# A change to a kernel

A Trainium2 kernel in raw Bass. Each change is traced through the code before it is run; then its result is given, and at the end why.

## The inputs

From the reference program:

~~~python
kernel_name = 'mk_gnn_preln_d1_gnn_r8_cac31f'
_drawn_inputs = setup_inputs
def setup_inputs(seed: int=0):
    np.random.seed(seed)
    _w = jnp.asarray
    def _rec_inputs():
        import jax
        import jax.numpy as jnp
        _gk = jax.random.key(seed)
        x = -0.0003713 + 1 * jax.random.normal(jax.random.fold_in(_gk, 1), (6250, 128), jnp.float32)
        _s = jax.random.randint(jax.random.fold_in(_gk, 2), (50000,), 0, 6250, jnp.int32)
        _d = jax.random.randint(jax.random.fold_in(_gk, 3), (50000,), 0, 6250, jnp.int32)
        _loop = jnp.arange(6250, dtype=jnp.int32)
        src = jnp.concatenate([_s, _d, _loop])
        dst = jnp.concatenate([_d, _s, _loop])
        _o = jnp.argsort(dst, stable=True)
        src = src[_o]
        dst = dst[_o]
        edge_type_8 = jax.random.randint(jax.random.fold_in(_gk, 12), (106250,), 0, 8, jnp.int32)
        return (x, src, dst, edge_type_8)
    x, src, dst, edge_type_8 = _rec_inputs()
    def _L0_gnn_setup():
        import jax, jax.numpy as jnp
        import numpy as np
        N_NODES = 12500
        N_EDGES = 75000
        DIM = 128
        NUM_RELS = 8
        key = jax.random.key(seed)
        k_x, k_ei, k_et, k_w, k_root = jax.random.split(key, 5)
        x = jax.random.normal(k_x, (N_NODES, DIM), dtype=jnp.float32)
        edge_index = jax.random.randint(k_ei, (2, N_EDGES), 0, N_NODES, dtype=jnp.int64)
        edge_type = jax.random.randint(k_et, (N_EDGES,), 0, NUM_RELS, dtype=jnp.int64)
        W = jax.random.normal(k_w, (NUM_RELS, DIM, DIM), dtype=jnp.float32) * 0.05
        W_root = jax.random.normal(k_root, (DIM, DIM), dtype=jnp.float32) * 0.05
        bias = jnp.zeros((DIM,), dtype=jnp.float32)
        return {'x': x, 'W': W, 'W_root': W_root, 'bias': bias, 'edge_index': edge_index, 'edge_type': edge_type}
    _L0_gnn_all = _L0_gnn_setup()
    _L0_gnn_in = {k: v for k, v in _L0_gnn_all.items() if k in ('W', 'W_root', 'bias')}
    del _L0_gnn_all
    return {'x': x, 'src': src, 'dst': dst, 'edge_type_8': edge_type_8, 'L0_gnn_W': _L0_gnn_in['W'], 'L0_gnn_W_root': _L0_gnn_in['W_root'], 'L0_gnn_bias': _L0_gnn_in['bias']}
def setup_inputs(seed=0):
    import zlib
    import numpy as np
    out = dict(_drawn_inputs(seed))
    spreads = {'L0_gnn_bias': (0.0, 0.1)}
    factors = {}
    for name, (base, spread) in spreads.items():
        noise = np.random.default_rng([zlib.crc32(name.encode()), seed]).standard_normal(out[name].shape)
        drawn = base * np.exp(spread * noise) if base else spread * noise
        out[name] = jnp.asarray(drawn.astype(out[name].dtype))
    for name, factor in factors.items():
        out[name] = (out[name] * factor).astype(out[name].dtype)
    return out
~~~

## The kernel

This version passes the check below. Parts that the changes do not touch are left out, as marked.

~~~python
from contextlib import ExitStack
from math import ceil, floor, sqrt
import numpy as np
import concourse.bass as bass
from concourse import mybir
P = 128
F = 128
R = 8
N = 6250
E = 106250
WHOLE = 48
SPARE = 5
RAW = P + SPARE
TILES = WHOLE + ceil((E - WHOLE * P) / RAW)
GT = 3
GROUPS = 5
IT = GT * GROUPS
BLK = 116
ITERS = ceil(TILES / IT)
BLOCKS = ceil(N / BLK)
LAG = 2
GALL = ceil(TILES / GT)
ENDG = (ITERS - 1) * GROUPS
LASTB = range(BLOCKS - LAG - 1, BLOCKS)
ENDB = LASTB[0] - 1
ENDI = ITERS - 2
EARLY = ENDI * GROUPS
LASTN = N - (BLOCKS - 1) * BLK
LC = N // P
REST = N - P * LC
REST_CUTS = (0, REST // 16 * 16, REST)
NORM_CUTS = [0, 4] + list(range(10, 47, 6)) + [LC + 1]
NORM_STEPS = len(NORM_CUTS) - 1
LOADS = 6
CH = BLOCKS // LOADS
BLK_CUTS = (0, BLK // 16 * 16, BLK)
RING = 5
LIVE = 4
SEG = BLK * R
RC = 126
RG = RC // GT
CHUNKS = ceil(TILES / RC)
ROWS_L = TILES - (CHUNKS - 1) * RC
PAD_DST = N
PAD_TYPE = 31
EPS = 1e-5
NODES_PER_TILE = N * RAW / E
FLAT = 6.0
def start_of(t):
    return t * P if t <= WHOLE else WHOLE * P + (t - WHOLE) * RAW
def window(j):
    a, b = j * NODES_PER_TILE, (j + 1) * NODES_PER_TILE
    spread = lambda nodes: FLAT * sqrt(nodes * N / E)
    return max(0, floor(a - spread(a))), ceil(b + 1 + spread(b))
EDGES_L = E - start_of(TILES - 1)
WINDOWS = [window(j) for j in range(GT)]
WINN = WINDOWS[-1][1]
WIN = WINN * R
OHW = max(b - a for a, b in WINDOWS) * R
SPAN = RING * BLK
TRASH = ceil(BLOCKS * SEG / P) * P
INV_STEPS = 3
ADDS = R + 1
VW = F + 4
XG = 8
AHEAD = LAG + 3
STATICS = LAG + 5
ZERO_CUTS = [0, 3200, 4800, 6400, 8000, 2 * R * (SPAN + WINN)]
ZERO_STEPS = len(ZERO_CUTS) - 1
H_STORES = 16 * (NORM_STEPS + len(REST_CUTS) - 1)
NODE_BITS = 13
NOWHERE = 1023
HOLE = float(NOWHERE << NODE_BITS)
LOOPS = 16
SLOTS = 32
ABOVE = 4096.0
LOOP_FLAG = 1024.0
PARTS = ((0, 1), (1, 2), (3, 2), (5, 2))
CHECKS = 4 * len(PARTS) + 5
RAW_TILES = ceil(E / P)
RAW_LAST = E - (RAW_TILES - 1) * P
assert WINN == 32 and BLOCKS == ITERS and GALL * GT == TILES and GALL == ENDG + 2 and CH * LOADS == BLOCKS
assert XG * GT > IT and XG <= 2 * GROUPS and N < 1 << NODE_BITS and WHOLE >= XG * GT and RC % GT == 0 and ROWS_L % GT == 0
def rgcn(nc, x, src, dst, etype, w, w_root, bias, out):
    f32, bf16, i32 = mybir.dt.float32, mybir.dt.bfloat16, mybir.dt.int32
    ALU, ACT, AX = mybir.AluOpType, mybir.ActivationFunctionType, mybir.AxisListType
    table = nc.dram_tensor("h_table", [N, F], f32, kind="Internal").ap()
    sums = nc.dram_tensor("segment_sums", [TRASH + P, VW], f32, kind="Internal").ap()
    with ExitStack() as ctx:
        def sb(name, shape, dt=f32):
            return ctx.enter_context(nc.sbuf_tensor(name, shape, dt))
        def pb(name, shape, dt=f32):
            return ctx.enter_context(nc.psum_tensor(name, shape, dt))
        def sem(name):
            return ctx.enter_context(nc.semaphore(name))
# ... lines 96 to 128 left out
        words_i = sb("words_i", [P, 2 * RC], i32)
        key_i = sb("key_i", [P, 2 * RC], i32)
        src_i = sb("src_i", [P, CHUNKS * RC], i32)
        key_f = sb("key_f", [P, CHUNKS * RC])
        loop_key = sb("loop_key", [GT * SLOTS, CHUNKS * RG])
        base = sb("base", [P, CHUNKS * RG])
        near = sb("near", [P, GALL])
        laps = sb("laps", [P, GALL])
        at_i = sb("at_i", [1, GALL], i32)
        idx = sb("idx", [P, IT], i32)
        hg = sb("hg", [P, 2 * IT, F])
        onehot = sb("onehot", [P, IT, OHW])
        loophot = sb("loophot", [GT * SLOTS, GROUPS, WIN], bf16)
        ring = sb("ring", [P, 2, R, SPAN + WINN])
        blk = sb("blk", [P, R, BLK])
        own_part = sb("own_part", [P, R, BLK])
        cnt_row = sb("cnt_row", [1, R, BLK])
        cnt = sb("cnt", [BLK, R])
        unflag = sb("unflag", [BLK, R])
        cnt1 = sb("cnt1", [BLK, R])
        inv = sb("inv", [BLK, R])
        h_own = sb("h_own", [P, F])
        hT = sb("hT", [P, BLK])
        even = sb("even", [BLK, F])
        w_sb = sb("w_sb", [P, R, F])
        wr_sb = sb("wr_sb", [P, F])
        bias_sb = sb("bias_sb", [1, F])
        ident = sb("ident", [P, P])
        ones = sb("ones", [P, P])
        ones_bf = sb("ones_bf", [P, P], bf16)
        flags_bf = sb("flags_bf", [GT * SLOTS, P], bf16)
# ... lines 160 to 183 left out
        g_x = sb("g_x", [P, F])
        g_out = sb("g_out", [P, F])
        g_h = sb("g_h", [P, VW])
        g_v = sb("g_v", [P, VW])
        g_key = sb("g_key", [P, P])
        g_eq = sb("g_eq", [P, P])
        g_low = sb("g_low", [P, P])
        g_before = sb("g_before", [P, P])
        g_col = sb("g_col", [P, 3])
        g_row = sb("g_row", [P, 1])
        g_s = hg[:, :, :].rearrange("p s f -> p (s f)")[:, 0:R * VW].rearrange("p (r v) -> p r v", r=R)
        g_c = sb("g_c", [P, R])
        acc = pb("acc", [P, GROUPS, 2, 256])
        fin = pb("fin", [P, 2, 512])
        zp = pb("zp", [P, 512])
        cntT = zp[0:BLK, P:P + R]
        ownT = zp[:, 256:256 + BLK]
        src0_in, consts_in = sem("src0_in"), sem("consts_in")
        edges_in = [sem("src_in"), sem("dst_in"), sem("type_in")]
        x_in = [sem(f"x_in{c}") for c in range(NORM_STEPS)]
        pads, ident_made, iota_made, laps_made, low_made, rows_made = (
            sem("pads"), sem("ident_made"), sem("iota_made"), sem("laps_made"), sem("low_made"), sem("rows_made"))
        eps_made, ones_made, zeros_made, ring_cleared, top_made = (
            sem("eps_made"), sem("ones_made"), sem("zeros_made"), sem("ring_cleared"), sem("top_made"))
        table_loaded = sem("table_loaded")
        stats_done, aggr_done, std_ready, rstd_done, norm_ready = (
            sem("stats_done"), sem("aggr_done"), sem("std_ready"), sem("rstd_done"), sem("norm_ready"))
        h_ready, h_stored = sem("h_ready"), sem("h_stored")
        t_stats_done, t_aggr_done, t_std_ready, t_rstd_done, t_norm_ready, t_h_ready = (
            sem("t_stats_done"), sem("t_aggr_done"), sem("t_std_ready"), sem("t_rstd_done"), sem("t_norm_ready"), sem("t_h_ready"))
        h_blocks_in, x_blocks_in = sem("h_blocks_in"), sem("x_blocks_in")
# ... lines 215 to 228 left out
        own_h, own_T, own_sb, own_part_made, blk_made = (
            sem("own_h"), sem("own_T"), sem("own_sb"), sem("own_part_made"), sem("blk_made"))
        cnt_T, cnt_sb, inv_step = sem("cnt_T"), sem("cnt_sb"), sem("inv_step")
        z_low, z_root, z_high = sem("z_low"), sem("z_root"), sem("z_high")
        term_added, y_ready, stored = sem("term_added"), sem("y_ready"), sem("stored")
# ... lines 234 to 242 left out
        block = ctx.enter_context(nc.Block())
        def static(i, value=0):
            return isinstance(i, int) and i == value
        def tiles_in(i, q):
            return GT if not isinstance(i, int) else max(0, min(GT, TILES - i * IT - q * GT))
        def block_of(i, lag):
            return i - lag if not isinstance(i, int) or 0 <= i - lag < BLOCKS else None
        def slot_at(i):
            return IT if isinstance(i, int) and i in (1, 3) else 0
        def uses_of(i):
            return (i // 2 + 1) if isinstance(i, int) and i < AHEAD - 1 else i - 1
        def from_x(i, q):
            return isinstance(i, int) and i * GROUPS + q < XG
        def part_at(i, q, step_i, step_q):
            if not isinstance(i, int) or q != step_q or not (i - step_i) % 2 or not 1 <= i - step_i <= 2 * len(PARTS) - 3:
                return None
            return (i - step_i + 1) // 2
        def terms_before(b):
            return (ADDS - 1) * b + (max(0, b - ENDB) if isinstance(b, int) else 0)
        def settled(eng):
            eng.sem_inc(passed, 1)
        def run_iterations(eng, iteration, end, before_loop=lambda: None):
            for i in range(0, STATICS):
                iteration(i)
            before_loop()
            with eng.Fori(STATICS, ENDI) as i:
                iteration(i)
            end()
# ... lines 271 to 282 left out
            def rows_of(v, t, rows, chunks, w, step=RAW):
                ap = [[step, rows], [1, w]] if chunks is None else [[step, rows], [RC * step, chunks], [1, w]]
                return bass.AP(v.tensor, start_of(t), ap)
            def chunks(a, v):
                w, done = RAW + (a == 1), edges_in[a]
                sp.dma_start(e_rows_i[0:WHOLE, a, 0, 0:w], rows_of(v, 0, WHOLE, None, w, P)).then_inc(done, 16)
                sp.dma_start(e_rows_i[WHOLE:RC, a, 0, 0:w], rows_of(v, WHOLE, RC - WHOLE, None, w)).then_inc(done, 16)
                sp.dma_start(e_rows_i[:, a, 1:CHUNKS - 1, 0:w], rows_of(v, RC, RC, CHUNKS - 2, w)).then_inc(done, 16)
                sp.dma_start(e_rows_i[0:ROWS_L - 1, a, CHUNKS - 1, 0:w],
                             rows_of(v, RC * (CHUNKS - 1), ROWS_L - 1, None, w)).then_inc(done, 16)
                sp.dma_start(e_rows_i[ROWS_L - 1:ROWS_L, a, CHUNKS - 1, 0:EDGES_L],
                             rows_of(v, TILES - 1, 1, None, EDGES_L)).then_inc(done, 16)
            x_rows = x[0:P * LC, :].rearrange("(p c) f -> p c f", c=LC)
            table_rows = table[0:P * LC, :].rearrange("(p c) f -> p c f", c=LC)
            def load_x(k):
                at = slice(NORM_CUTS[k], min(NORM_CUTS[k + 1], LC))
                sp.dma_start(x_all[:, at, :], x_rows[:, at, :]).then_inc(x_in[k], 16)
                if k == NORM_STEPS - 1:
                    for a, e in zip(REST_CUTS[:-1], REST_CUTS[1:]):
                        sp.dma_start(x_all[a:e, LC, :], x[P * LC + a:P * LC + e, :]).then_inc(x_in[k], 16)
# ... lines 303 to 332 left out
            def store(b, n):
                sp.wait_ge(y_ready, b + 1)
                sp.dma_start(out[bass.ds(b * BLK, n), :],
                             x_all[0:n, bass.ds(b, 1), :].rearrange("p a f -> p (a f)")).then_inc(stored, 16)
# ... lines 337 to 345 left out
                def edges(t, n, before):
                    if before is not None:
                        sp.wait_ge(g_added, before)
                    for to, v in ((g_src, src), (g_dst, dst), (g_typ, etype)):
                        sp.dma_start(to[0:n, :], v[bass.ds(t * P, n)].rearrange("(e a) -> e a", a=1)).then_inc(g_edges, 16)
# ... lines 351 to 356 left out
                def block_io(b, n, before):
                    if before is not None:
                        sp.wait_ge(g_stored, before)
                    sp.dma_start(g_s[0:n, :, :], sums[bass.ds(b * SEG, n * R), :]
                                 .rearrange("(n r) c -> n r c", r=R)).then_inc(g_sums_in, 16)
                    sp.dma_start(g_x[0:n, :], x[bass.ds(b * BLK, n), :]).then_inc(g_in, 16)
                    sp.wait_ge(g_y, b + 1)
                    sp.dma_start(out[bass.ds(b * BLK, n), :], g_out[0:n, :]).then_inc(g_stored, 16)
# ... lines 365 to 371 left out
        def _(pool):
# ... lines 373 to 391 left out
            nc.gpsimd.memset(ones_bf[:, :], 1.0).then_inc(ones_made, 1)
            nc.gpsimd.memset(flags_bf[:, :], LOOP_FLAG).then_inc(ones_made, 1)
            def first_gathers(i):
                for j in range(IT):
# ... lines 396 to 404 left out
                    nc.gpsimd.indirect_dma_start(
                        out=hg[:, slot, :], out_offset=None, in_=x if from_x(i, j // GT) else table,
                        in_offset=bass.IndirectOffsetOnAxis(ap=src_i[:, t:t + 1], axis=0)).then_inc(gathered[slot], 16)
            def gathers(i, n):
                for j in range(n):
                    if j % GT == 0:
                        pool.wait_ge(idx_ready, (i - AHEAD + 1) * GROUPS + j // GT + 1)
                        settled(pool)
                    nc.gpsimd.indirect_dma_start(
                        out=hg[:, j, :], out_offset=None, in_=table,
                        in_offset=bass.IndirectOffsetOnAxis(ap=idx[:, j:j + 1], axis=0)).then_inc(gathered[j], 16)
# ... lines 416 to 424 left out
            with pool.If(general):
# ... lines 426 to 432 left out
                with pool.Fori(0, RAW_TILES) as t:
# ... lines 434 to 440 left out
                    nc.gpsimd.indirect_dma_start(
                        out=sums, out_offset=bass.IndirectOffsetOnAxis(ap=g_put[:, :], axis=0),
                        in_=g_v[:, :], in_offset=None, compute_op=ALU.add).then_inc(g_added, 16)
        @block.scalar
        def _(act):
# ... lines 446 to 448 left out
            def deviations(k):
                at = slice(NORM_CUTS[k], NORM_CUTS[k + 1])
                act.wait_ge(aggr_done, k + 1)
                nc.scalar.activation(std[:, at], mv[:, at, 1], ACT.Sqrt, bias=eps[:, :]).then_inc(std_ready, 1)
            def tile_deviations(q):
                at = slice(q * GT, (q + 1) * GT)
                act.wait_ge(t_aggr_done, q + 1)
                nc.scalar.activation(t_std[:, at], t_mv[:, at, 1], ACT.Sqrt, bias=eps[:, :]).then_inc(t_std_ready, 1)
            def typed_offsets(c):
                nc.scalar.activation(e_rows[:, 2, c, 0:RAW], e_rows_i[:, 2, c, 0:RAW], ACT.Identity,
                                     bias=minus_base[:, c:c + 1], scale=float(WINN)).then_inc(type_conv, 1)
# ... lines 460 to 481 left out
            def words_to_sbuf(part):
                c0, n = PARTS[part]
                act.wait_ge(words_T, part + 1)
                if part:
                    act.wait_ge(src_ready, part)
                nc.scalar.activation(words_i[:, 0:n * RC], wordsT[:, 0:n * RC], ACT.Identity,
                                     bias=hole[:, :]).then_inc(words_sb, 1)
            def keys_to_float(part):
                c0, n = PARTS[part]
                act.wait_ge(key_i_ready, part + 1)
                nc.scalar.activation(key_f[:, c0 * RC:(c0 + n) * RC], key_i[:, 0:n * RC], ACT.Copy).then_inc(key_ready, 1)
            words_to_sbuf(0)
            keys_to_float(0)
            def tile_h(q):
                act.wait_ge(t_norm_ready, q + 1)
                for t in range(q * GT, (q + 1) * GT):
                    nc.scalar.activation(hg[:, t, :], hg[:, t, :], ACT.Relu, bias=t_nmr[:, t:t + 1],
                                         scale=t_rstd[:, t:t + 1]).then_inc(t_h_ready, 1)
            def stage(g, q, ahead):
                act.wait_ge(group_summed, g + 1)
                settled(act)
                nc.scalar.activation(idx[:, q * GT:(q + 1) * GT], src_i[:, bass.ds((g + ahead) * GT, GT)],
                                     ACT.Copy).then_inc(idx_ready, 1)
            def own(b):
                if static(b):
                    act.wait_ge(h_blocks_in, 16 * (LOADS * (len(BLK_CUTS) - 1) + 1))
                else:
                    act.wait_ge(own_T, b)
                settled(act)
                nc.scalar.activation(h_own[0:BLK, :], h_all[0:BLK, bass.ds(b, 1), :].rearrange("p a f -> p (a f)"),
                                     ACT.Copy).then_inc(own_h, 1)
            def own_to_sbuf(b):
                act.wait_ge(own_T, b + 1)
                if not static(b):
                    act.wait_ge(z_root, b)
                    settled(act)
                    act.wait_ge(own_part_made, b)
                settled(act)
                nc.scalar.activation(hT[:, :], ownT, ACT.Copy).then_inc(own_sb, 1)
            def slot_of(b):
                return bass.ds((b % RING) * BLK, BLK)
            def take_counts(b, slot):
                act.wait_ge(summed, b + 1)
                if not static(b):
                    act.wait_ge(cnt_T, b)
                settled(act)
                nc.scalar.activation(cnt_row[:, :, :], ring[0:1, 1, :, slot], ACT.Copy).then_inc(cnt_taken, 1)
            def counts_to_sbuf(b):
                act.wait_ge(cnt_T, b + 1)
                if not static(b):
                    act.wait_ge(inv_step, INV_STEPS * b)
                settled(act)
                nc.scalar.activation(cnt[:, :], cntT, ACT.Copy).then_inc(cnt_sb, 1)
            def clear(b, slot, a):
                if a:
                    act.wait_ge(cnt_taken, b + 1)
                    settled(act)
                    act.wait_ge(own_part_made, b + 1)
                else:
                    act.wait_ge(blk_made, b + 1)
                settled(act)
                nc.scalar.activation(ring[:, a, :, slot], zeros[:, :].rearrange("p (r n) -> p r n", r=R),
                                     ACT.Copy).then_inc(slot_clear, 1)
            def iteration(i):
                b = block_of(i, LAG)
                slot = slot_of(b) if b is not None else None
                for q in range(GROUPS):
                    g = i * GROUPS + q
                    if from_x(i, q):
                        if g + 1 < XG:
                            tile_deviations(g + 1)
                        tile_h(g)
                    if static(i) and q == 1:
                        for c in range(1, CHUNKS):
                            typed_offsets(c)
# ... lines 557 to 591 left out
            def all_sources():
                act.wait_ge(src_ready, len(PARTS))
# ... lines 594 to 596 left out
            with act.If(general):
                def block_h(b, n):
# ... lines 599 to 603 left out
                    act.wait_ge(g_own_T, b + 1)
                    nc.scalar.activation(hT[:, 0:n], zp[:, 0:n], ACT.Copy).then_inc(g_own_sb, 1)
                    act.wait_ge(g_T, b + 1)
                    settled(act)
                    for r in range(R):
                        at = (r % (R // 2)) * BLK
                        nc.scalar.activation(blk[:, r, 0:n], fin[:, r // (R // 2), at:at + n], ACT.Copy).then_inc(g_means_sb, 1)
                block_h(0, BLK)
                with act.Fori(1, BLOCKS - 1) as b:
# ... lines 613 to 615 left out
        def _(dve):
# ... lines 617 to 620 left out
            def clear_ring(step):
                nc.vector.memset(ring_flat[:, ZERO_CUTS[step]:ZERO_CUTS[step + 1]], 0.0).then_inc(ring_cleared, 1)
# ... lines 623 to 627 left out
            def moments(k):
                dve.wait_ge(x_in[k], 16 * (len(REST_CUTS) if k == NORM_STEPS - 1 else 1))
                for c in range(NORM_CUTS[k], NORM_CUTS[k + 1]):
                    last = nc.vector.bn_stats(stats[:, c, :], x_all[:, c, :])
                last.then_inc(stats_done, 1)
                if k:
                    scales(k - 1)
                dve.wait_ge(stats_done, k + 1)
                for c in range(NORM_CUTS[k], NORM_CUTS[k + 1]):
                    last = nc.vector.bn_aggr(mv[:, c, :], stats[:, c, :])
                last.then_inc(aggr_done, 1)
            def scales(k):
                at = slice(NORM_CUTS[k], NORM_CUTS[k + 1])
                dve.wait_ge(std_ready, k + 1)
                nc.vector.reciprocal(rstd[:, at], std[:, at]).then_inc(rstd_done, 1)
                dve.wait_ge(rstd_done, k + 1)
                nc.vector.scalar_tensor_tensor(out=nmr[:, at], in0=mv[:, at, 0], scalar=-1.0,
                                               in1=rstd[:, at], op0=ALU.mult, op1=ALU.mult).then_inc(norm_ready, 1)
            def tile_moments(q):
                for t in range(q * GT, (q + 1) * GT):
                    dve.wait_ge(gathered[t], 16)
                    last = nc.vector.bn_stats(t_stats[:, t, :], hg[:, t, :])
                last.then_inc(t_stats_done, 1)
                dve.wait_ge(t_stats_done, q + 1)
                for t in range(q * GT, (q + 1) * GT):
                    last = nc.vector.bn_aggr(t_mv[:, t, :], t_stats[:, t, :])
                last.then_inc(t_aggr_done, 1)
            def tile_scales(q):
                at = slice(q * GT, (q + 1) * GT)
                dve.wait_ge(t_std_ready, q + 1)
                nc.vector.reciprocal(t_rstd[:, at], t_std[:, at]).then_inc(t_rstd_done, 1)
                dve.wait_ge(t_rstd_done, q + 1)
                nc.vector.scalar_tensor_tensor(out=t_nmr[:, at], in0=t_mv[:, at, 0], scalar=-1.0,
                                               in1=t_rstd[:, at], op0=ALU.mult, op1=ALU.mult).then_inc(t_norm_ready, 1)
            dst_of = e_rows[:, 1, :, :]
            def group_heads():
                dve.wait_ge(dst_conv, 1)
                dve.wait_ge(ident_made, 2)
                nc.vector.tensor_tensor(heads[:, :, :], heads_of[:, :, 0].unsqueeze(1).to_broadcast([RC, CHUNKS, RG]),
                                        dst_of[:, :, 0].unsqueeze(2).to_broadcast([RC, CHUNKS, RG]),
                                        ALU.mult).then_inc(heads_ready, 1)
                nc.vector.tensor_copy(lead[:, :, :], heads_of[:, :, 0].unsqueeze(2)
                                      .to_broadcast([RC, RG, GT])).then_inc(heads_ready, 1)
            def first_ranks():
                dve.wait_ge(rows_made, 1)
                nc.vector.tensor_scalar(off1[:, :], row_at[:, :], WHOLE - 0.5, 1000.0, ALU.is_lt, ALU.mult).then_inc(off_step, 1)
                nc.vector.tensor_scalar(off2[:, :], row_at[:, :], TILES - 1.5, 1000.0, ALU.is_gt, ALU.mult).then_inc(off_step, 1)
                dve.wait_ge(off_step, 2)
                nc.vector.scalar_tensor_tensor(out=off[:, :], in0=off1[:, :], scalar=1.0, in1=off2[:, :],
                                               op0=ALU.add, op1=ALU.add).then_inc(off_step, 1)
                dve.wait_ge(off_step, 3)
                nc.vector.tensor_tensor(rank_from[:, :], dst_of[:, :, 0], off[:, :], ALU.subtract).then_inc(off_step, 1)
                dve.wait_ge(off_step, 4)
            def group_bases():
                dve.wait_ge(base_T, 2)
                nc.vector.tensor_scalar(minus_base[:, :], leadT, -1.0, None, ALU.mult).then_inc(minus_base_ready, 1)
                nc.vector.tensor_copy(base[:, :], baseT).then_inc(base_ready, 1)
            steps = [0]
            def counted(instruction):
                steps[0] += 1
                return instruction.then_inc(prep_step, 1)
            def prep_done():
                dve.wait_ge(prep_step, steps[0])
            def run_ends(part):
                c0, n = PARTS[part]
                d = dst_of[:, c0:c0 + n, :]
                dve.wait_ge(type_conv, c0 + n)
                counted(nc.vector.tensor_tensor(ends[:, 0:n, :], d[:, :, 0:RAW], d[:, :, 1:RAW + 1], ALU.subtract))
                counted(nc.vector.tensor_tensor(near_key[:, 0:n, :], d[:, :, 0:RAW], e_rows[:, 2, c0:c0 + n, 0:RAW], ALU.add))
                prep_done()
                if part == 0:
                    counted(nc.vector.memset(ends[0:WHOLE, 0, P:RAW], 0.0))
                    prep_done()
# ... lines 701 to 717 left out
            def spare_into_hole(part, k):
                c0, n = PARTS[part]
                counted(nc.vector.scalar_tensor_tensor(
                    out=fill[:, k % 2, 0:n, :], in0=rank[:, 0:n, 0:P], scalar=-(k + 1.0),
                    in1=words[:, 0:n, P + k:P + k + 1].to_broadcast([RC, n, P]), op0=ALU.is_equal, op1=ALU.mult))
                prep_done()
                last = nc.vector.tensor_tensor(words[:, 0:n, 0:P], words[:, 0:n, 0:P], fill[:, k % 2, 0:n, :], ALU.add)
                if k == SPARE - 1:
                    last.then_inc(words_full, 1)
                else:
                    counted(last)
                    prep_done()
            def loop_tops(part):
                c0, n = PARTS[part]
                for k in range(n):
                    counted(nc.vector.max(out=top[:, c0 + k, 0:8], in_=loop_val[:, k, :]))
                prep_done()
                for k in range(n):
                    counted(nc.vector.match_replace(out=loop_rest[:, k, :], in_to_replace=top[:, c0 + k, 0:8],
                                                    in_values=loop_val[:, k, :], imm_value=0.0))
                prep_done()
                for k in range(n):
                    last = nc.vector.max(out=top[:, c0 + k, 8:LOOPS], in_=loop_rest[:, k, :])
                last.then_inc(top_full, 1)
# ... lines 742 to 755 left out
            def loop_keys(part):
                c0, n = PARTS[part]
                dve.wait_ge(loops_T, part + 1)
                nc.vector.tensor_scalar(loop_key[:, c0 * RG:(c0 + n) * RG], loopsT[:, 0:n * RG],
                                        -1.0, ABOVE, ALU.mult, ALU.add).then_inc(loop_key_ready, 1)
            check_steps = [0]
            def checked(instruction):
                check_steps[0] += 1
                return instruction.then_inc(check_step, 1)
            def checks_done():
                dve.wait_ge(check_step, check_steps[0])
            def loops_differ(part):
                c0, n = PARTS[part]
                checked(nc.vector.scalar_tensor_tensor(out=unequal[:, 0:n, :], in0=e_rows[:, 0, c0:c0 + n, 0:RAW], scalar=HOLE,
                                                       in1=dst_of[:, c0:c0 + n, 0:RAW], op0=ALU.add, op1=ALU.subtract))
                checks_done()
                checked(nc.vector.tensor_tensor(unequal[:, 0:n, :], unequal[:, 0:n, :], ends[:, 0:n, :], ALU.mult))
                checks_done()
            def extremes(part):
                c0, n = PARTS[part]
                for k, (v, op) in enumerate(((ends, ALU.max), (ends, ALU.min), (unequal, ALU.max), (unequal, ALU.min))):
                    checked(nc.vector.tensor_reduce(ext[0:RC, 4 * part + k:4 * part + k + 1], v[:, 0:n, :], AX.XY, op))
# ... lines 778 to 805 left out
            def windows_in_ring():
# ... lines 807 to 814 left out
                dve.wait_ge(near_step, 3)
                nc.vector.tensor_tensor(near[:, :], near[:, :], low[:, 0:GALL], ALU.add).then_inc(near_step, 1)
                dve.wait_ge(laps_made, 1)
                dve.wait_ge(near_step, 4)
                nc.vector.tensor_scalar(laps[:, :], near[:, :], laps_at[:, 0:1], None, ALU.is_ge).then_inc(laps_ready, 1)
            def places():
                dve.wait_ge(laps_T, 1)
                nc.vector.scalar_tensor_tensor(out=at_i[:, :], in0=lapsT, scalar=-float(SPAN), in1=near[0:1, :],
                                               op0=ALU.mult, op1=ALU.add).then_inc(at_ready, 1)
                dve.wait_ge(at_ready, 1)
                dve.wait_ge(ring_cleared, ZERO_STEPS)
            by_node = iota[:, :].rearrange("p (r n) -> p r n", r=R)
            def onehots(i, q, n, between):
                g = i * GROUPS + q
                if not static(i):
                    dve.wait_ge(group_summed, g - GROUPS + 1)
                for j in range(n):
                    t = q * GT + j
                    a, e = WINDOWS[j]
                    nc.vector.tensor_scalar(onehot[:, t, 0:(e - a) * R].rearrange("p (r n) -> p r n", r=R), by_node[:, :, a:e],
                                            key_f[:, bass.ds(i * IT + t, 1)], None,
                                            ALU.is_equal).then_inc(onehot_ready, 1)
                    if between:
                        between.pop(0)()
                nc.vector.tensor_scalar(loophot[:, q, :], iota[0:GT * SLOTS, :], loop_key[:, bass.ds(g, 1)], None,
                                        ALU.is_equal).then_inc(loophot_ready, 1)
            def add_group(g, q, n, cleared_slots):
                start = dve.value_load(at_i[0:1, bass.ds(g, 1)], min_val=0, max_val=SPAN - 1)
                at = bass.ds(start, WINN)
                if cleared_slots is not None:
                    dve.wait_ge(slot_clear, cleared_slots)
                if not static(g):
                    dve.wait_ge(group_added, g)
                dve.wait_ge(group_summed, g + 1)
                nc.vector.tensor_tensor(ring[:, :, :, at], ring[:, :, :, at],
                                        acc[:, q, :, :].rearrange("p a (r n) -> p a r n", r=R),
                                        ALU.add).then_inc(group_added, 1)
            def finish_sums(b, groups):
                dve.wait_ge(group_added, groups)
                def fold():
                    k = b // RING
                    nc.vector.tensor_tensor(ring[:, :, :, 0:WINN], ring[:, :, :, 0:WINN], ring[:, :, :, SPAN:],
                                            ALU.add).then_inc(fold_done, 1)
                    dve.wait_ge(fold_done, 2 * k + 1)
                    if isinstance(b, int) and b + RING >= BLOCKS:
                        return
                    nc.vector.memset(ring[:, :, :, SPAN:], 0.0).then_inc(fold_done, 1)
                    dve.wait_ge(fold_done, 2 * k + 2)
                    settled(dve)
                if not isinstance(b, int):
                    with dve.If((b % RING) == 0):
                        fold()
                elif b % RING == 0:
                    fold()
                dve.sem_inc(summed, 1)
            def make_block(b):
                slot = bass.ds((b % RING) * BLK, BLK)
                dve.wait_ge(own_sb, b + 1)
                settled(dve)
                nc.vector.scalar_tensor_tensor(out=own_part[:, :, :], in0=ring[:, 1, :, slot], scalar=LOOP_FLAG / 2,
                                               in1=hT[:, :].unsqueeze(1).to_broadcast([P, R, BLK]),
                                               op0=ALU.is_ge, op1=ALU.mult).then_inc(own_part_made, 1)
                if not static(b):
                    dve.wait_ge(z_high, b)
                    settled(dve)
                dve.wait_ge(own_part_made, b + 1)
                settled(dve)
                nc.vector.tensor_tensor(blk[:, :, :], ring[:, 0, :, slot], own_part[:, :, :], ALU.add).then_inc(blk_made, 1)
            def inverse_counts(b):
                def without_flag():
                    dve.wait_ge(cnt_sb, b + 1)
                    nc.vector.tensor_scalar(unflag[:, :], cnt[:, :], LOOP_FLAG / 2, 1.0 - LOOP_FLAG, ALU.is_ge,
                                            ALU.mult).then_inc(inv_step, 1)
                def at_least_one():
                    dve.wait_ge(inv_step, INV_STEPS * b + 1)
                    nc.vector.scalar_tensor_tensor(out=cnt1[:, :], in0=cnt[:, :], scalar=1.0, in1=unflag[:, :],
                                                   op0=ALU.max, op1=ALU.add).then_inc(inv_step, 1)
                def inverse():
                    if not static(b):
                        dve.wait_ge(y_ready, b)
                    dve.wait_ge(inv_step, INV_STEPS * b + 2)
                    settled(dve)
                    nc.vector.reciprocal(inv[:, :], cnt1[:, :]).then_inc(inv_step, 1)
                return [without_flag, at_least_one, inverse]
            def add_terms(b, terms):
                x_b = x_all[0:BLK, bass.ds(b, 1), :].rearrange("p a f -> p (a f)")
                def term(k):
                    def step():
                        done = y_ready if k == ADDS - 1 else term_added
                        if k == 0:
                            if static(b):
                                dve.wait_ge(x_blocks_in, 16 * (LOADS * (len(BLK_CUTS) - 1) + 1))
                            dve.wait_ge(z_root, b + 1)
                            nc.vector.tensor_tensor(x_b, zp[0:BLK, 0:F], x_b, ALU.add).then_inc(done, 1)
                            return
                        r = k - 1
                        if r == 0:
                            dve.wait_ge(z_low, b + 1)
                            dve.wait_ge(inv_step, INV_STEPS * (b + 1))
                        if r == R // 2:
                            dve.wait_ge(z_high, b + 1)
                        dve.wait_ge(term_added, terms_before(b) + k)
                        at = (r % (R // 2)) * F
                        nc.vector.scalar_tensor_tensor(out=x_b, in0=fin[0:BLK, r // (R // 2), at:at + F],
                                                       scalar=inv[:, r:r + 1], in1=x_b,
                                                       op0=ALU.mult, op1=ALU.add).then_inc(done, 1)
                    return step
                return [term(k) for k in terms]
# ... lines 923 to 1022 left out
            def in_turn(steps):
                for step in steps:
                    step()
            def add_last_terms(b):
                x_b = x_all[0:BLK, b, :]
                dve.wait_ge(z_root, b + 1)
                nc.vector.tensor_tensor(x_b, zp[0:BLK, 0:F], x_b, ALU.add).then_inc(term_added, 1)
                dve.wait_ge(z_low, b + 1)
                dve.wait_ge(inv_step, INV_STEPS * (b + 1))
                for r in range(R):
                    z = fin[0:BLK, r // (R // 2), (r % (R // 2)) * F:(r % (R // 2) + 1) * F]
                    if r == R // 2:
                        dve.wait_ge(z_high, b + 1)
                    if r == 0:
                        dve.wait_ge(y_ready, b)
                        nc.vector.tensor_scalar(even[:, :], z, inv[:, r:r + 1], None, ALU.mult).then_inc(term_added, 1)
                    else:
                        to = x_b if r % 2 else even[:, :]
                        dve.wait_ge(term_added, terms_before(b) + r)
                        nc.vector.scalar_tensor_tensor(out=to, in0=z, scalar=inv[:, r:r + 1], in1=to,
                                                       op0=ALU.mult, op1=ALU.add).then_inc(term_added, 1)
                dve.wait_ge(term_added, terms_before(b + 1))
                nc.vector.tensor_tensor(x_b, even[:, :], x_b, ALU.add).then_inc(y_ready, 1)
            def end():
                b1, b2, b3 = LASTB
                onehots(ENDI, 0, GT, [])
                add_group(EARLY - 2, 3, GT, None)
                onehots(ENDI, 1, GT, inverse_counts(ENDB - 1))
                add_group(EARLY - 1, 4, GT, None)
                finish_sums(ENDB, EARLY)
                finish_sums(b1, EARLY)
                onehots(ENDI, 2, GT, add_terms(ENDB - 1, range(0, 3)))
                add_group(EARLY, 0, GT, 2 * ENDB)
                make_block(ENDB)
                onehots(ENDI, 3, GT, add_terms(ENDB - 1, range(3, 6)))
                add_group(EARLY + 1, 1, GT, None)
                in_turn(add_terms(ENDB - 1, range(6, ADDS)))
                onehots(ENDI, 4, GT, inverse_counts(ENDB))
                for q in range(2):
                    onehots(ITERS - 1, q, GT, [])
                add_last_terms(ENDB)
                add_group(EARLY + 2, 2, GT, None)
                make_block(b1)
                add_group(EARLY + 3, 3, GT, None)
                in_turn(inverse_counts(b1))
                dve.wait_ge(bad_sum, 1)
                nc.vector.tensor_scalar(flag[:, :], badT, 1.0, None, ALU.min).then_inc(flag_ready, 1)
                add_last_terms(b1)
                add_group(EARLY + 4, 4, GT, None)
                finish_sums(b2, ENDG)
# ... lines 1073 to 1084 left out
            with dve.If(general):
                def chained(ins, k):
                    ins.then_inc(g_step, 1)
                    dve.wait_ge(g_step, k)
                    settled(dve)
# ... lines 1090 to 1092 left out
                TILE_STEPS = 6
                def edge_tile(t):
# ... lines 1095 to 1107 left out
                    key = g_seg[:, 0:1]
                    nc.vector.tensor_scalar(g_key[:, :], ones[:, :], key, None, ALU.mult).then_inc(g_keys, 1)
                    dve.wait_ge(g_spread, t + 1)
                    nc.vector.tensor_scalar(g_eq[:, :], fin[:, 0, 0:P], key, None, ALU.is_equal).then_inc(g_eq_ready, 1)
                    dve.wait_ge(g_eq_ready, t + 1)
                    chained(nc.vector.tensor_tensor(g_before[:, :], g_eq[:, :], g_low[:, :], ALU.mult), s0 + 2)
# ... lines 1114 to 1118 left out
                    nc.vector.scalar_tensor_tensor(out=g_put[:, :], in0=g_col[:, 1:2], scalar=g_col[:, 2:3],
                                                   in1=g_row[:, :], op0=ALU.mult, op1=ALU.add).then_inc(g_put_written, 1)
                    dve.wait_ge(g_put_written, t + 1)
                    dve.wait_ge(g_summed, t + 1)
                    settled(dve)
                    nc.vector.tensor_copy(g_v[:, :], fin[:, 1, 0:VW]).then_inc(g_put_ready, 1)
                edge_tile(0)
                with dve.Fori(1, RAW_TILES - 1) as t:
                    edge_tile(t)
                edge_tile(RAW_TILES - 1)
                def block_means(b, n, first_step):
                    dve.wait_ge(g_in, 16 * (b + 1))
                    dve.wait_ge(g_sums_in, 16 * (b + 1))
                    settled(dve)
                    chained(nc.vector.tensor_scalar(g_c[0:n, :], g_s[0:n, :, F], 1.0, None, ALU.max), first_step + 1)
                    chained(nc.vector.reciprocal(g_c[0:n, :], g_c[0:n, :]), first_step + 2)
                    for r in range(R):
                        last = nc.vector.tensor_scalar(g_s[0:n, r, 0:F], g_s[0:n, r, 0:F], g_c[0:n, r:r + 1], None, ALU.mult)
                    last.then_inc(g_means, 1)
                    dve.wait_ge(g_z, b + 1)
                    settled(dve)
                    nc.vector.tensor_tensor(g_out[0:n, :], zp[0:n, 0:F], g_x[0:n, :], ALU.add).then_inc(g_y, 1)
                steps_before = 2 + RAW_TILES * TILE_STEPS
                with dve.Fori(0, BLOCKS - 1) as b:
# ... lines 1143 to 1145 left out
        def _(pe):
# ... lines 1147 to 1155 left out
            def word_transposes(part):
                c0, n = PARTS[part]
                pe.wait_ge(words_full, part + 1)
                for k in range(n):
                    last = nc.tensor.transpose(wordsT[:, k * RC:(k + 1) * RC], words[:, k, 0:P], ident[0:RC, 0:RC])
                last.then_inc(words_T, 1)
            def loop_transposes(part):
                c0, n = PARTS[part]
                pe.wait_ge(top_full, part + 1)
                pe.wait_ge(words_sb, part + 1)
                for k in range(n):
                    for j in range(GT):
                        last = nc.tensor.matmul(loopsT[j * SLOTS:(j + 1) * SLOTS, k * RG:(k + 1) * RG],
                                                top[:, c0 + k, :], heads_of[:, :, j], start=True, stop=True,
                                                tile_position=(0, j * SLOTS))
                last.then_inc(loops_T, 1)
# ... lines 1172 to 1177 left out
            def count_laps():
                pe.wait_ge(laps_ready, 1)
                nc.tensor.matmul(lapsT, ones[:, 0:1], laps[:, :], start=True, stop=True).then_inc(laps_T, 1)
            def sums_of(i, q, n):
# ... lines 1182 to 1185 left out
                for j in range(n):
# ... lines 1187 to 1193 left out
                    else:
                        pe.wait_ge(gathered[slot], 16 * uses_of(i))
                    nc.tensor.matmul(both[:, 0, :, a:e], hg[:, slot, :], hot.rearrange("p (r n) -> p r n", r=R),
                                     start=(j == 0), stop=(j == n - 1), skip_group_check=True)
                    halves = hot.bitcast(bf16).rearrange("p (r n h) -> p r n h", r=R, h=2)[:, :, :, 1]
                    nc.tensor.matmul(both[:, 1, :, a:e], ones_bf[:, :], halves,
                                     start=False, stop=False, skip_group_check=True)
                pe.wait_ge(loophot_ready, g + 1)
                nc.tensor.matmul(acc[:, q, 1, :], flags_bf[:, :], loophot[:, q, :],
                                 start=False, stop=True, skip_group_check=True).then_inc(group_summed, 1)
            def own_transpose(b):
                pe.wait_ge(own_h, b + 1)
                if not static(b):
                    pe.wait_ge(term_added, terms_before(b - 1) + 1)
                nc.tensor.transpose(ownT, h_own[0:BLK, :], ident[0:BLK, 0:BLK]).then_inc(own_T, 1)
            def count_transposes(b):
                pe.wait_ge(cnt_taken, b + 1)
                pe.wait_ge(own_sb, b + 1)
                settled(pe)
                for r in range(R):
                    last = nc.tensor.transpose(cntT[:, r:r + 1], cnt_row[:, r, :], ident[0:1, 0:1])
                last.then_inc(cnt_T, 1)
            def relations(b, r0, r1, done):
                if r0 == 0:
                    pe.wait_ge(blk_made, b + 1)
                if not static(b) and r0 % (R // 2) == 0:
                    if r0 == 0:
                        pe.wait_ge(term_added, terms_before(b - 1) + R // 2 + 1)
                    else:
                        pe.wait_ge(y_ready, b)
                for r in range(r0, r1):
                    at = (r % (R // 2)) * F
                    last = nc.tensor.matmul(fin[0:BLK, r // (R // 2), at:at + F], blk[:, r, :], w_sb[:, r, :],
                                            start=True, stop=True)
                if done is not None:
                    last.then_inc(done, 1)
            def root(n, first_one):
                nc.tensor.matmul(zp[0:n, 0:F], hT[:, 0:n], wr_sb[:, :], start=first_one, stop=False)
                return nc.tensor.matmul(zp[0:n, 0:F], ones[0:1, 0:n], bias_sb[:, :], start=False, stop=True)
            def root_of(b):
                pe.wait_ge(cnt_sb, b + 1)
                root(BLK, True).then_inc(z_root, 1)
            def iteration(i):
                b, done = block_of(i, LAG), block_of(i, LAG + 1)
                for q in range(GROUPS):
# ... lines 1239 to 1268 left out
            def check_sum():
                pe.wait_ge(loop_key_ready, len(PARTS))
# ... lines 1271 to 1308 left out
            with pe.If(general):
                with pe.Fori(0, RAW_TILES) as t:
                    pe.wait_ge(g_keys, t + 1)
                    nc.tensor.matmul(fin[:, 0, 0:P], g_key[:, :], ident[:, :], start=True, stop=True).then_inc(g_spread, 1)
                    pe.wait_ge(g_eq_ready, t + 1)
                    pe.wait_ge(g_gathered, 16 * (t + 1))
                    nc.tensor.matmul(fin[:, 1, 0:VW], g_eq[:, :], g_h[:, :], start=True, stop=True).then_inc(g_summed, 1)
                def block_out(b, n):
                    pe.wait_ge(g_own, b + 1)
# ... lines 1318 to 1331 left out
_INS = ["x", "src", "dst", "edge_type_8", "L0_gnn_W", "L0_gnn_W_root", "L0_gnn_bias"]
def kernel(**inputs):
# ... lines 1334 to 1337 left out
    for name in _INS:
        a = np.ascontiguousarray(inputs[name])
        arrays[f"in_{name}"] = a
        args.append(nc.dram_tensor(f"in_{name}", a.shape, mybir.dt.from_np(a.dtype), kind="ExternalInput").ap())
    out = nc.dram_tensor("out_0", (N, F), mybir.dt.float32, kind="ExternalOutput").ap()
# ... lines 1343 to 1346 left out
~~~

## The check

Each version is built for the chip and then run in the instruction-level simulator with its race detector on. The run must end, and the outputs must be finite and agree with the reference within bounds. A version can fail by a data race, a semaphore race, a deadlock, NaN or inf, wrong values, a read of memory that it has not written, or a refusal by the build. The simulator fills memory that was never written with NaN and refuses most reads of bytes that still belong to an earlier tile.

## Change 1, to the kernel above

~~~diff
--- before.py
+++ after.py
@@ -141,7 +141,6 @@
         loophot = sb("loophot", [GT * SLOTS, GROUPS, WIN], bf16)
         ring = sb("ring", [P, 2, R, SPAN + WINN])
         blk = sb("blk", [P, R, BLK])
-        own_part = sb("own_part", [P, R, BLK])
         cnt_row = sb("cnt_row", [1, R, BLK])
         cnt = sb("cnt", [BLK, R])
         unflag = sb("unflag", [BLK, R])
@@ -196,6 +195,7 @@
         acc = pb("acc", [P, GROUPS, 2, 256])
         fin = pb("fin", [P, 2, 512])
         zp = pb("zp", [P, 512])
+        own_part = fin[:, 0, 0:R // 2 * BLK].rearrange("p (r n) -> p r n", r=R // 2)
         cntT = zp[0:BLK, P:P + R]
         ownT = zp[:, 256:256 + BLK]
         src0_in, consts_in = sem("src0_in"), sem("consts_in")
@@ -514,8 +514,6 @@
                 act.wait_ge(own_T, b + 1)
                 if not static(b):
                     act.wait_ge(z_root, b)
-                    settled(act)
-                    act.wait_ge(own_part_made, b)
                 settled(act)
                 nc.scalar.activation(hT[:, :], ownT, ACT.Copy).then_inc(own_sb, 1)
             def slot_of(b):
@@ -536,9 +534,9 @@
                 if a:
                     act.wait_ge(cnt_taken, b + 1)
                     settled(act)
-                    act.wait_ge(own_part_made, b + 1)
+                    act.wait_ge(own_part_made, 2 * b + 2)
                 else:
-                    act.wait_ge(blk_made, b + 1)
+                    act.wait_ge(blk_made, 2 * b + 2)
                 settled(act)
                 nc.scalar.activation(ring[:, a, :, slot], zeros[:, :].rearrange("p (r n) -> p r n", r=R),
                                      ACT.Copy).then_inc(slot_clear, 1)
@@ -869,17 +867,20 @@
                 dve.sem_inc(summed, 1)
             def make_block(b):
                 slot = bass.ds((b % RING) * BLK, BLK)
-                dve.wait_ge(own_sb, b + 1)
-                settled(dve)
-                nc.vector.scalar_tensor_tensor(out=own_part[:, :, :], in0=ring[:, 1, :, slot], scalar=LOOP_FLAG / 2,
-                                               in1=hT[:, :].unsqueeze(1).to_broadcast([P, R, BLK]),
-                                               op0=ALU.is_ge, op1=ALU.mult).then_inc(own_part_made, 1)
-                if not static(b):
-                    dve.wait_ge(z_high, b)
-                    settled(dve)
-                dve.wait_ge(own_part_made, b + 1)
-                settled(dve)
-                nc.vector.tensor_tensor(blk[:, :, :], ring[:, 0, :, slot], own_part[:, :, :], ALU.add).then_inc(blk_made, 1)
+                dve.wait_ge(own_T, b + 1)
+                for half, z_done in ((0, z_low), (1, z_high)):
+                    rs = slice(half * (R // 2), (half + 1) * (R // 2))
+                    if half == 0 and not static(b):
+                        dve.wait_ge(term_added, terms_before(b - 1) + R // 2 + 1)
+                    if half == 1:
+                        dve.wait_ge(blk_made, 2 * b + 1)
+                    nc.vector.scalar_tensor_tensor(out=own_part, in0=ring[:, 1, rs, slot], scalar=LOOP_FLAG / 2,
+                                                   in1=ownT.unsqueeze(1).to_broadcast([P, R // 2, BLK]),
+                                                   op0=ALU.is_ge, op1=ALU.mult).then_inc(own_part_made, 1)
+                    if not static(b):
+                        dve.wait_ge(z_done, b)
+                    dve.wait_ge(own_part_made, 2 * b + half + 1)
+                    nc.vector.tensor_tensor(blk[:, rs, :], ring[:, 0, rs, slot], own_part, ALU.add).then_inc(blk_made, 1)
             def inverse_counts(b):
                 def without_flag():
                     dve.wait_ge(cnt_sb, b + 1)
@@ -1209,18 +1210,16 @@
             def count_transposes(b):
                 pe.wait_ge(cnt_taken, b + 1)
                 pe.wait_ge(own_sb, b + 1)
+                pe.wait_ge(own_part_made, 2 * b + 2)
                 settled(pe)
                 for r in range(R):
                     last = nc.tensor.transpose(cntT[:, r:r + 1], cnt_row[:, r, :], ident[0:1, 0:1])
                 last.then_inc(cnt_T, 1)
             def relations(b, r0, r1, done):
                 if r0 == 0:
-                    pe.wait_ge(blk_made, b + 1)
-                if not static(b) and r0 % (R // 2) == 0:
-                    if r0 == 0:
-                        pe.wait_ge(term_added, terms_before(b - 1) + R // 2 + 1)
-                    else:
-                        pe.wait_ge(y_ready, b)
+                    pe.wait_ge(blk_made, 2 * b + 2)
+                if not static(b) and r0 == R // 2:
+                    pe.wait_ge(y_ready, b)
                 for r in range(r0, r1):
                     at = (r % (R // 2)) * F
                     last = nc.tensor.matmul(fin[0:BLK, r // (R // 2), at:at + F], blk[:, r, :], w_sb[:, r, :],
~~~

### Trace

1. Hunks in order.
   - `own_part` in SBUF is removed.
   - `own_part` becomes a view of `fin[:, 0, 0:464]`, shaped [128, 4, 116], in the first bank of `fin`.
   - `own_to_sbuf` drops its wait on `own_part_made` and one `settled`.
   - `clear` waits for `own_part_made` and `blk_made` at 2b+2.
   - `make_block` waits for `own_T`, reads `ownT` in `zp` instead of `hT`, and works in two halves of four relations. It has new waits on `term_added`, `z_low` and `z_high`.
   - `count_transposes` gains a wait on `own_part_made` at 2b+2.
   - `relations` waits for `blk_made` at 2b+2 and drops its `term_added` wait for r0 = 0.
   - No hunk touches `end`, `add_terms`, or the visible calls of `make_block`.

2. Shapes and operands. R // 2 * BLK = 464 fp32 = 1856 bytes, inside a 2 KiB bank. The first instruction has `ring` (SBUF) and `ownT` (PSUM) as tensor inputs. The second has `ring` and `own_part` (PSUM). The Trainium skill's PSUM page allows VectorE one PSUM tensor input, and each instruction has one. The output dtype is fp32. These operands are legal, and SBUF use only shrinks.

3. Counts. Each block now increments `own_part_made` and `blk_made` twice, so block b ends at 2b+2. Block 0 ends at 2 and block 50 at 102. `clear`, `relations` and `count_transposes` use 2b+2. Inside `make_block`, half 0 waits for 2b+1 of `own_part_made` and half 1 for 2b+2; half 1 first waits for `blk_made` at 2b+1. The numbers agree, and that last wait also keeps half 1 from overwriting `own_part` under half 0's add.

4. Is `hT` still protected after the lost wait in `own_to_sbuf`? Its old VectorE reader in `make_block` is gone. Its printed reader on the normal path is `root`, and `act.wait_ge(z_root, b)` covers the previous block's. That removal is sound.

5. Is `ownT` overwritten while VectorE still reads it? `own_transpose(b+1)` waits for `terms_before(b) + 1`, the root term of block b. That term waits for `z_root`, which follows `cnt_sb`, then `cnt_T`, then `count_transposes` with `pe.wait_ge(own_part_made, 2 * b + 2)`. The transpose is therefore ordered after both reads.

6. Do ScalarE and VectorE read `zp` together? `own_to_sbuf(b)` waits for `own_T` at b+1 and `make_block(b)` waits for the same value. No printed line orders the copy into `hT` against the two reads by `scalar_tensor_tensor`. The old code had VectorE wait for `own_sb` and read SBUF. The skill's PSUM page says that a ScalarE read with a VectorE read of one bank and quadrant collides on the chip. This is an open hazard, dependent on timing, and both accesses are reads; whether the check's detector counts it is not shown.

7. Is the first bank of `fin` free when half 0 writes it? `relations(b-1)` puts z for r = 0..3 there, and terms k = 1..4 of block b-1 read it. The new line is `dve.wait_ge(term_added, terms_before(b - 1) + R // 2 + 1)`, which asks for terms k = 0..4, five increments. As a guard of the bytes this is the right number. For b = 0 it is skipped; earlier uses of `fin` lie partly in left-out lines.

8. Who increments `term_added`, and can the wait be met at that place? In the printed lines, `add_terms` and `add_last_terms`, both on VectorE. `make_block` is also on VectorE, so it waits for its own engine's work. Such a wait can pass only if terms 0..4 of block b-1 stand earlier in VectorE's program. The old wait for that value stood in `relations`, on TensorE, where VectorE could go on and supply it.

9. The order in `end` is fully printed at the place that matters. BLOCKS = 54 and LASTB = 51..53, so ENDB = 50. The lines are:
   - `onehots(ENDI, 2, GT, add_terms(ENDB - 1, range(0, 3)))`
   - `add_group(EARLY, 0, GT, 2 * ENDB)`
   - `make_block(ENDB)`
   - `onehots(ENDI, 3, GT, add_terms(ENDB - 1, range(3, 6)))`

   So `make_block(50)` comes after terms 0, 1, 2 of block 49 and before terms 3, 4, 5.

10. Values. `terms_before(49)` = 8·49 + max(0, 49 − 50) = 392. Term k of block 49, for k > 0, itself waits for 392 + k, which confirms the count. After terms 0..2, `term_added` is 395. `make_block(50)` is not static, so it waits for 392 + 4 + 1 = 397. The missing two increments come from terms 3 and 4, which VectorE reaches only past this wait.

11. Could another engine supply the two? In the printed lines no other engine increments `term_added`. The value 392 + k asked by every term after term 0 fixes the count for the passing order, and an extra increment would break those guards. `between.pop(0)()` runs one step after each of the three one-hots, so exactly three terms are issued before `make_block`. VectorE stops for ever.

12. Do the others then end? `relations(50)` on TensorE needs `blk_made` at 102. It cannot proceed past that need, and the store of block 49 needs `y_ready` at 50, which comes from term 8. The run cannot end.

13. Earlier blocks. VectorE's `iteration` is left out, so its order is unknown. If it splits terms the same way, block 1 already stops: it asks for 0 + 5 with three done. Otherwise the stop is at block 50 at the latest.

14. Remaining places. `make_block(51)` follows `add_last_terms(50)`. It asks for `terms_before(50) + 5` = 405, and `add_last_terms(50)` brings the count to 409, so that call would pass. `z_low` and `z_high` at b are for block b-1 and come from TensorE without need of block b. `relations` for r0 = 4 keeps its `y_ready` wait. `add_terms` itself is consistent with the new use of `fin`, since `relations(b)` writes the bank only after `blk_made` at 2b+2.

15. Weighing. The self-wait of VectorE is certain on every schedule, by 397 against 395. The unordered reads of `zp` occur as early as block 0, but they are a read pair dependent on timing and may not be reported. The forecast is a hang of VectorE in `make_block`, with the bank conflict as the lesser possibility.

Verdict before the run: it deadlocks (chance of passing: 2 in 100).

### Result

The version failed with a data race.

~~~text
PsumBankConflict: PSUM bank conflict (core 0): Activation READ(zp) and the earlier DVE READ(zp) both use PSUM bank 7, partitions 0-31, and nothing orders them: the earlier instruction is DVE instruction #336 and engine Activation is only synchronized with DVE instructions through #325.
Prior Instruction I-1928 : DVE TensorScalarPtr wait:S[own_T]>=1 out=[dt.float32@fin_set:[[1024, 128], [1, 464]]] in=[dt.float32@ring_set+4896:[[9792, 128], [612, 4], [1, 116]], 512, dt.float32@zp_set+256:[[512, 128], [0, 4], [1, 116]]] op0=AluOpType.is_ge reverse0=False op1=AluOpType.mult reverse1=False apply_transpose=False is_tensor_scalar_addr=False is_scalar_tensor_tensor=True is_tensor_tensor_scan=False negate_second_output=False  update:S[own_part_made]++1
Current Instruction I-821 : ACT Activation out=[dt.float32@hT_set:[[116, 128], [1, 116]]] in=[dt.float32@zp_set+256:[[512, 128], [1, 116]], 0, 1, 0] func=ActivationFunctionType.Copy  update:S[own_sb]++1
~~~

## Trying a fix

Step 6 found the reported fault: I-821, the ScalarE copy in `own_to_sbuf`, and I-1928, `make_block`'s `scalar_tensor_tensor`, both read `ownT` in bank 7 after `own_T` alone. Reading `hT` after `own_sb` again removes the second reader, so `count_transposes` needs no `own_part_made`, and `own_to_sbuf` must again protect `hT`. Steps 8 to 10 found a second fault, 397 against 395. Moving calls in `end` would not mend a left-out `iteration` that likely has the same order. After terms 0..2, columns 0..255 of the first bank of `fin` are free, and two relations take 2 * 116 = 232. A pair at a time therefore needs only `terms_before(b - 1) + 3`, which is 395. Terms 3 and 4 still read columns 256..511, so `relations` needs its old wait back. Both counters end at 4b+4.

~~~diff
--- before.py
+++ after.py
@@ -196,5 +196,5 @@
         fin = pb("fin", [P, 2, 512])
         zp = pb("zp", [P, 512])
-        own_part = fin[:, 0, 0:R // 2 * BLK].rearrange("p (r n) -> p r n", r=R // 2)
+        own_part = fin[:, 0, 0:2 * BLK].rearrange("p (r n) -> p r n", r=2)
         cntT = zp[0:BLK, P:P + R]
         ownT = zp[:, 256:256 + BLK]
@@ -515,4 +515,6 @@
                 if not static(b):
                     act.wait_ge(z_root, b)
+                    settled(act)
+                    act.wait_ge(own_part_made, 4 * b)
                 settled(act)
                 nc.scalar.activation(hT[:, :], ownT, ACT.Copy).then_inc(own_sb, 1)
@@ -535,7 +537,7 @@
                     act.wait_ge(cnt_taken, b + 1)
                     settled(act)
-                    act.wait_ge(own_part_made, 2 * b + 2)
+                    act.wait_ge(own_part_made, 4 * b + 4)
                 else:
-                    act.wait_ge(blk_made, 2 * b + 2)
+                    act.wait_ge(blk_made, 4 * b + 4)
                 settled(act)
                 nc.scalar.activation(ring[:, a, :, slot], zeros[:, :].rearrange("p (r n) -> p r n", r=R),
@@ -868,17 +870,18 @@
             def make_block(b):
                 slot = bass.ds((b % RING) * BLK, BLK)
-                dve.wait_ge(own_T, b + 1)
-                for half, z_done in ((0, z_low), (1, z_high)):
-                    rs = slice(half * (R // 2), (half + 1) * (R // 2))
-                    if half == 0 and not static(b):
-                        dve.wait_ge(term_added, terms_before(b - 1) + R // 2 + 1)
-                    if half == 1:
-                        dve.wait_ge(blk_made, 2 * b + 1)
+                dve.wait_ge(own_sb, b + 1)
+                settled(dve)
+                for k, z_done in enumerate((z_low, None, z_high, None)):
+                    rs = slice(2 * k, 2 * k + 2)
+                    if k == 0 and not static(b):
+                        dve.wait_ge(term_added, terms_before(b - 1) + 3)
+                    if k:
+                        dve.wait_ge(blk_made, 4 * b + k)
                     nc.vector.scalar_tensor_tensor(out=own_part, in0=ring[:, 1, rs, slot], scalar=LOOP_FLAG / 2,
-                                                   in1=ownT.unsqueeze(1).to_broadcast([P, R // 2, BLK]),
+                                                   in1=hT[:, :].unsqueeze(1).to_broadcast([P, 2, BLK]),
                                                    op0=ALU.is_ge, op1=ALU.mult).then_inc(own_part_made, 1)
-                    if not static(b):
+                    if z_done is not None and not static(b):
                         dve.wait_ge(z_done, b)
-                    dve.wait_ge(own_part_made, 2 * b + half + 1)
+                    dve.wait_ge(own_part_made, 4 * b + k + 1)
                     nc.vector.tensor_tensor(blk[:, rs, :], ring[:, 0, rs, slot], own_part, ALU.add).then_inc(blk_made, 1)
             def inverse_counts(b):
@@ -1211,5 +1214,4 @@
                 pe.wait_ge(cnt_taken, b + 1)
                 pe.wait_ge(own_sb, b + 1)
-                pe.wait_ge(own_part_made, 2 * b + 2)
                 settled(pe)
                 for r in range(R):
@@ -1218,7 +1220,10 @@
             def relations(b, r0, r1, done):
                 if r0 == 0:
-                    pe.wait_ge(blk_made, 2 * b + 2)
-                if not static(b) and r0 == R // 2:
-                    pe.wait_ge(y_ready, b)
+                    pe.wait_ge(blk_made, 4 * b + 4)
+                if not static(b) and r0 % (R // 2) == 0:
+                    if r0 == 0:
+                        pe.wait_ge(term_added, terms_before(b - 1) + R // 2 + 1)
+                    else:
+                        pe.wait_ge(y_ready, b)
                 for r in range(r0, r1):
                     at = (r % (R // 2)) * F
~~~

VectorE no longer reads `zp` in `make_block`, and its `term_added` wait asks for exactly the three terms that `end` issues before the call. Pairs are serialised by `blk_made`, and TensorE writes the bank only after 4b+4 and term 4. The open risks are left-out lines: a different order in `iteration`, a literal wait on `own_part_made` or `blk_made`, or a preparation tensor in the first bank of `fin`. A pass is more likely than not. Chance of passing: 66 in 100.

The patched version passed the check.

The run confirms that the patched lines are ordered and that the run ends, in the simulator and not on a chip. The patch cures both faults. It gives up the direct read of `ownT` and the two halves, and keeps `own_part` in PSUM. No hunk was tested alone. That the left-out `iteration` has the order of `end` was a guess, on which the choice of pairs over moving calls rested.

## Why change 1 failed

The Trainium skill's PSUM page decides the case: no two engines may use one bank and quadrant together, reads against reads included. Before the change VectorE waited for `own_sb` and read `hT` in SBUF. The second fault's rule is that an engine may wait only for increments of its own that stand earlier in its program. By that page overlapping reads raise an error on a chip and mostly get wrong data.

The trace in hindsight. Step 6 found the exact pair, then left it as "an open hazard" because "whether the check's detector counts it is not shown". The page that step 6 cites counts reads against reads, and the result reports the conflict as a data race. Step 15 then called it "a read pair dependent on timing" and ranked the hang first. Two waits on the same `own_T` value give no order, so the conflict stands from block 0, whereas the printed hang needs block 50.

The arithmetic of steps 9 to 11 holds, but the conflict stopped the version first, so the hang itself was not run. The patched version asks for no more than the printed order supplies there, so it does not have that fault.

Step 4 holds for the changed version, in which VectorE no longer reads `hT`; the patched version reads it again and restores the wait for the previous block. Step 1 has a slip without effect: `make_block` already waited for `z_high`, so that wait is not new.

To carry over. When a change makes a second engine read a PSUM tile directly, find the wait that orders it against every other engine's access to that bank and quadrant, reads included. Rank such a conflict in the first block ahead of a hang in a late one.
